# A change to a kernel

A Trainium2 kernel in Tile for eight cores. Each change is traced through the code before it is run; then its result is given, and at the end why.

## The inputs

From the reference program:

~~~python
kernel_name = 'mk_hybrid_d1_jaxref_r4_96247f'
~~~

The reference program's inputs, by name, type and shape, before any split over the cores:

~~~text
L0_attn_a_x: bfloat16 [16, 512, 256]
L0_attn_a_ln_gamma: bfloat16 [256]
L0_attn_a_ln_beta: bfloat16 [256]
L0_attn_a_Wq: bfloat16 [256, 256]
L0_attn_a_bq: bfloat16 [256]
L0_attn_a_Wk: bfloat16 [256, 256]
L0_attn_a_bk: bfloat16 [256]
L0_attn_a_Wv: bfloat16 [256, 256]
L0_attn_a_bv: bfloat16 [256]
L0_attn_a_Wo: bfloat16 [256, 256]
L0_attn_a_bo: bfloat16 [256]
L0_attn_b_Wq: bfloat16 [256, 256]
L0_attn_b_bq: bfloat16 [256]
L0_attn_b_Wk: bfloat16 [256, 256]
L0_attn_b_bk: bfloat16 [256]
L0_attn_b_Wv: bfloat16 [256, 256]
L0_attn_b_bv: bfloat16 [256]
L0_attn_b_Wo: bfloat16 [256, 256]
L0_attn_b_bo: bfloat16 [256]
L0_attn_b_pos_bias: bfloat16 [16, 1023]
L0_ffn_w_gate: bfloat16 [704, 256]
L0_ffn_w_up: bfloat16 [704, 256]
L0_ffn_w_down: bfloat16 [256, 704]
~~~

## The kernel

This version passes the check below. Parts that the changes do not touch are left out, as marked.

~~~python
import numpy as np
import ml_dtypes
import concourse.bass as bass
import concourse.tile as tile
from concourse import mybir
F32 = mybir.dt.float32
BF = mybir.dt.bfloat16
FP16 = mybir.dt.float16
U16 = mybir.dt.uint16
AF = mybir.ActivationFunctionType
ALU = mybir.AluOpType
AX = mybir.AxisListType
PSUM = bass.MemoryType.PSUM
D = 256
L = 512
# ... lines 16 to 18 left out
EPS = 1e-5
NEG = -1.0e9
PFX_A = "L0_attn_a_"
PFX_B = "L0_attn_b_"
# ... lines 23 to 26 left out
def _bf(a):
    return np.asarray(a, np.float32).astype(ml_dtypes.bfloat16)
def _consts():
    c = {}
    c["ident"] = _bf(np.eye(128))
    j64 = np.zeros((128, 64))
    for p in range(128):
        j64[p, 63 - p % 64] = 1.0
    c["j64"] = _bf(j64)
    neg = np.zeros((128, 2, 128))
    i64 = np.zeros((128, 64))
    for p in range(128):
        i64[p, p % 64] = 1.0
        for cc in range(2):
            neg[p, cc, : 64 * cc + p % 64] = NEG
    c["negm"] = _bf(neg.reshape(128, 256))
    c["i64"] = _bf(i64)
    dsel = np.zeros((128, 2, 4, 32))
    sel = np.zeros((128, 4, 2, 128))
    for q in range(4):
        for r in range(4):
            for cc in range(2):
                dsel[32 * r + 16, cc, q, cc * 16 + 4 * q + r] = 1.0
                sel[cc * 16 + 4 * q + r, q, cc, 32 * r : 32 * r + 16] = 1.0
    c["dsel"] = _bf(dsel.reshape(128, 256))
    c["sel"] = _bf(sel.reshape(128, 8 * 128))
    blk = np.zeros((128, 128))
    for p in range(128):
# ... lines 55 to 61 stand in the diff
    rope = np.concatenate([np.cos(fr).T[m], np.sin(fr).T[m]], axis=1).astype(np.float32)
# ... lines 63 to 87 stand in the diff
    nc = k.nc
# ... lines 89 to 159 stand in the diff
    return out
def prep_b(k, ins):
    nc, cp, sp = k.nc, k.const, k.prep
    k.wB = {}
    for n in ("Wq", "Wk", "Wv", "Wo"):
        t = sp.tile([128, 2, D], BF, name="rawB_" + n, tag="raw", bufs=4)
        src = ins[PFX_B + n]
        if n == "Wo":
            for kk in range(2):
                nc.sync.dma_start(
                    out=t[:, kk, :],
                    in_=src[:, :].rearrange("(b t) f -> t b f", t=16)[8 * kk : 8 * kk + 8],
                )
            tp = sp.tile([128, 2, 512], BF, name="padB_" + n, tag="wopad")
            nc.gpsimd.memset(tp[:], 0.0)
            for o in range(2):
                nc.gpsimd.tensor_copy(
                    tp[:, o, :].rearrange("p (h e) -> p h e", e=32)[:, :, 0:16], t[:, o, :].rearrange("p (h e) -> p h e", e=16)
                )
            nk = 4
        else:
            nc.sync.dma_start(out=t[:], in_=src[:, :].rearrange("(k p) f -> p k f", p=128))
            tp = sp.tile([128, 2, D], BF, name="permB_" + n, tag="perm")
            for o in range(2):
                nc.gpsimd.tensor_copy(tp[:, o, :].rearrange("p (t b) -> p t b", t=16), t[:, o, :].rearrange("p (b t) -> p t b", t=16))
            nk = 2
        pad = n in ("Wq", "Wk")
        wt = cp.tile([128, nk, 512 if pad else D], BF, name="wB_" + n)
        if pad:
            nc.gpsimd.memset(wt[:], 0.0)
# ... lines 190 to 196 stand in the diff
                    wt[:, kk, :].rearrange("p (h e) -> p h e", e=32)[:, :, 0:16], ps[:, kk, :].rearrange("p (h e) -> p h e", e=16)
                )
# ... lines 199 to 207 stand in the diff
    for i, n in enumerate(("bq", "bk")):
        pv = prow[:, i * 512 : (i + 1) * 512].rearrange("a (h e) -> a h e", e=32)
        nc.vector.tensor_copy(pv[:, :, 0:16], rows[:, i * D : (i + 1) * D].rearrange("a (h e) -> a h e", e=16))
        if n == "bk":
            nc.vector.memset(pv[:, :, 16:17], 1.0)
    k.bvB = cp.tile([1, D], BF, name="bvB")
    nc.sync.dma_start(out=k.bvB[:], in_=ins[PFX_B + "bv"][:].rearrange("(a f) -> a f", a=1))
# ... lines 215 to 221 stand in the diff
        t = cp.tile([128, 960], BF, name=f"T{c}")
        for g in range(2):
            src = bass.AP(base.tensor, base.offset + (4 * (c // 2) + c % 2 + 2 * g) * 1023, [[1, 64], [1, 960]])
            nc.sync.dma_start(out=t[64 * g : 64 * g + 64, :], in_=src)
        k.T.append(t)
def quant_w(k, src, P, C, N, nm):
    nc, sp = k.nc, k.prep
    nb = N // 16
    v = nc.vector
    ab = sp.tile([P, C, N], BF, name="qab" + nm)
    v.tensor_scalar(ab[:].bitcast(U16), src[:].bitcast(U16), 0x7FFF, None, ALU.bitwise_and)
    sc = sp.tile([P, C, nb], F32, name="qsc" + nm)
    v.tensor_reduce(sc[:], ab[:].rearrange("p c (b t) -> p c b t", t=16), AX.X, ALU.max)
    v.tensor_scalar(sc[:], sc[:], 1.0 / 6.0, 1e-12, ALU.mult, ALU.max)
    rs = sp.tile([P, C, nb], F32, name="qrs" + nm)
    v.reciprocal(rs[:], sc[:])
    v.tensor_scalar(rs[:], rs[:], 2.0**-14, None, ALU.mult)
    v.tensor_scalar(sc[:], sc[:], 2.0**14, None, ALU.mult)
    xs = sp.tile([P, C, N], FP16, name="qxs" + nm)
    out = sp.tile([P, C, N], BF, name="qout" + nm)
    for c in range(C):
        v.tensor_tensor(
            xs[:, c, :].rearrange("p (b t) -> p b t", t=16),
            src[:, c, :].rearrange("p (b t) -> p b t", t=16),
            rs[:, c, :].unsqueeze(2).to_broadcast([P, nb, 16]),
            ALU.mult,
        )
    q = ab[:].bitcast(U16)
    v.tensor_scalar(q, xs[:].bitcast(U16), -0.25, 1.0 / 512.0, ALU.add, ALU.mult)
    v.tensor_scalar(xs[:].bitcast(U16), q, 512.0, None, ALU.mult)
    for c in range(C):
        v.tensor_tensor(
            out[:, c, :].rearrange("p (t b) -> p b t", t=16),
            xs[:, c, :].rearrange("p (b t) -> p b t", t=16),
            sc[:, c, :].unsqueeze(2).to_broadcast([P, nb, 16]),
            ALU.mult,
        )
    return out
def load_ffn(k, ins):
    nc, sp = k.nc, k.prep
    pid = nc.sync.partition_id()
    k.rawgu = sp.tile([88, 2, D], BF, name="raw_gu")
    for w, n in enumerate(("gate", "up")):
        src = ins["L0_ffn_w_" + n][:, :].rearrange("(b c tt) f -> c tt b f", c=8, tt=2)
        for tt in range(2):
            nc.sync.dma_start(out=k.rawgu[tt * 44 : (tt + 1) * 44, w, :], in_=src[bass.ds(pid, 1), tt])
    k.rawd = sp.tile([32, 1, FF], BF, name="raw_d")
    src = ins["L0_ffn_w_down"][:, :].rearrange("(b c tt) f -> c tt b f", c=8, tt=2)
    for tt in range(2):
        nc.sync.dma_start(out=k.rawd[tt * 16 : (tt + 1) * 16, 0, :], in_=src[bass.ds(pid, 1), tt])
def prep_ffn(k):
    nc, cp, sp = k.nc, k.const, k.prep
# ... lines 274 to 282 stand in the diff
            o = w * 176 + kk * 88
            nc.tensor.transpose(ps[:, o : o + 88], qgu[:, w, kk * 128 : (kk + 1) * 128], k.ident[0:88, 0:88])
    for c in range(6):
        n = 128 if c < 5 else 64
# ... lines 287 to 296 stand in the diff
        inc = cc.remote_dma_broadcast_einops(k.wall[:], mine[:], remote_sem=recv, repeat="R p f -> S p R f")
        cc.wait_inc(recv, inc, acquire=[k.wall[:]])
def w_gu(k, w, kk, n0):
    o = w * 176 + kk * 88
    return k.wall[:, n0 // 88 : n0 // 88 + 4, o : o + 88]
def w_down(k, c, n):
    return k.wall[0:n, :, 352 + 32 * c : 384 + 32 * c]
# ... lines 304 to 316 stand in the diff
def transpose_in(k, src, xt, n0, eng):
    nc = k.nc
    n = src.shape[1]
# ... lines 320 to 326 stand in the diff
    else:
        nc.vector.tensor_copy(dst, ps[:])
def proj(k, xt, w, ch, name):
    nc = k.nc
    ps = mm_tile(k, [128, L], F32, name)
    for kk in range(2):
        nc.tensor.matmul(ps[:], lhsT=w[:, kk, ch * 128 : (ch + 1) * 128], rhs=xt[:, kk, :], start=kk == 0, stop=kk == 1)
    return ps
def proj_v(k, xt, wv, bv, vp):
    nc = k.nc
    for j in range(0, 4, 2):
        ps = mm_tile(k, [128, 2, D], F32, "pv")
        for jj in range(2):
            for kk in range(2):
                nc.tensor.matmul(
                    ps[:, jj, :],
                    lhsT=xt[:, kk, (j + jj) * 128 : (j + jj + 1) * 128],
                    rhs=wv[:, kk, :],
                    start=kk == 0,
                    stop=False,
                )
            nc.tensor.matmul(ps[:, jj, :], lhsT=k.ones[0:1, 0:128], rhs=bv[:], start=False, stop=True)
        nc.vector.tensor_copy(
            vp[:, j : j + 2, :].rearrange("p j (h e) -> p j h e", e=32)[:, :, :, 0:16],
            ps[:].rearrange("p j (h e) -> p j h e", e=16),
        )
def qk_a(k, st):
    nc = k.nc
    xt = st.xt
    q = k.work.tile([128, 2, L], BF, name="qA", tag="q")
    kt = k.work.tile([128, 4, 2, L], BF, name="kA", tag="k")
    kv = [kt[:, p] for p in range(4)]
    for ch in range(2):
        for i, n in enumerate(("Wq", "Wk")):
            p0 = proj(k, xt, k.wA[n], ch, "p0")
            t1 = k.work.tile([128, L], F32, name="rt1", tag="rt1")
            nc.vector.scalar_tensor_tensor(t1[:], p0[:], k.bA[:, 4 * i + ch : 4 * i + ch + 1], k.cosT, ALU.add, ALU.mult)
            p1 = proj(k, xt, k.wA[n + "r"], ch, "p1")
            t2 = k.work.tile([128, L], F32, name="rt2", tag="rt2")
            nc.vector.scalar_tensor_tensor(t2[:], p1[:], k.bA[:, 4 * i + 2 + ch : 4 * i + 3 + ch], k.sinT, ALU.add, ALU.mult)
            if n == "Wq":
                nc.gpsimd.tensor_tensor(q[:, ch, :], t1[:], t2[:], ALU.add)
            else:
                kr = k.work.tile([128, L], BF, name="kr", tag="kr")
# ... lines 371 to 377 stand in the diff
    xt = st.xt
    q = k.work.tile([128, 4, L], BF, name="qB", tag="q")
    kt = k.work.tile([128, 2, 4, L], BF, name="kB", tag="k")
    for c in range(4):
        p0 = mm_tile(k, [128, L], F32, "p0")
        for kk in range(2):
            nc.tensor.matmul(
                p0[:], lhsT=k.wB["Wq"][:, kk, c * 128 : (c + 1) * 128], rhs=xt[:, kk, :], start=kk == 0, stop=False, skip_group_check=True
# ... lines 386 to 399 stand in the diff
    nc = k.nc
    q0 = ih * HL
    if kind == "A":
        kc, qc = st.kv[2 * quad + p][:, ch], st.q[:, ch]
    else:
        kc, qc = st.kv[p][:, 2 * ch + quad], st.q[:, 2 * ch + quad]
    for c in range(2):
        for x in range(2):
            rows = slice(64 * x, 64 * x + 64)
            nc.tensor.matmul(
                s[64 * c : 64 * c + 64, x, i0:HL],
                lhsT=kc[rows, jb * 128 + 64 * c : jb * 128 + 64 * c + 64],
                rhs=qc[rows, q0 + i0 : q0 + HL],
                start=True,
                stop=kind == "A" and jb // 2 != ih,
                tile_position=(64 * x, 64 * c),
            )
    if kind == "A" and jb // 2 != ih:
        return
    for c in range(2):
        for x in range(2):
            rows = slice(64 * x, 64 * x + 64)
            if kind == "A":
                lhsT, rhs, w = k.i64[rows, :], k.negm[rows, 128 * c : 128 * c + 128], 128
            else:
                x0 = 448 - 128 * jb - 64 * c + q0
                lhsT, rhs, w = k.j64[rows, :], k.T[2 * (2 * ch + quad) + p][rows, x0 : x0 + HL], HL
            nc.tensor.matmul(
                s[64 * c : 64 * c + 64, x, i0 : i0 + w], lhsT=lhsT, rhs=rhs, start=False, stop=True, tile_position=(64 * x, 64 * c)
            )
def attention(k, kind, st, vp, ih):
    nc = k.nc
    nj = 2 * ih + 2 if kind == "A" else 4
    ob = k.work.tile([128, 4, HL], BF, name="ob", tag="ob")
    def pv(o, pt, ch, jb, i0):
        for quad in range(2):
            for r in range(4):
                h = ch * 8 + (4 * (r // 2) + 2 * quad + r % 2 if kind == "A" else 4 * quad + r)
                nc.tensor.matmul(
                    o[32 * r : 32 * r + 32, quad, i0:HL],
                    lhsT=vp[:, jb, 32 * h : 32 * h + 32],
                    rhs=pt[:, 4 * quad + r, i0:HL],
# ... lines 442 to 444 left out
                    skip_group_check=True,
                )
        if jb == nj - 1:
            nc.scalar.copy(ob[:, 2 * ch : 2 * ch + 2, :], o[:])
            if ch == 1:
                st.done[ih] = ob
    for ch in range(2):
        o = k.po.tile([128, 2, HL], F32, name="o")
        for jb in range(nj):
            i0 = max(0, jb * 128 - ih * HL) if kind == "A" else 0
            pt = k.ppool.tile([128, 8, HL], BF, name="pt")
            for quad in range(2):
                for p in range(2):
# ... lines 458 to 464 stand in the diff
                    k.pvq.append(lambda o=o, pt=pt, c=ch, j=jb, z=i0: pv(o, pt, c, j, z))
                yield
# ... lines 467 to 474 stand in the diff
    for c in range(2):
        for q in range(4):
            nc.tensor.matmul(den[:], lhsT=k.dsel[:, c, q, :], rhs=ob[:, q, c * 128 : (c + 1) * 128], start=n == 0, stop=n == 7)
            n += 1
# ... lines 479 to 484 stand in the diff
        for q in range(2):
            for c in range(2):
                nc.tensor.matmul(
# ... lines 488 to 500 stand in the diff
            nc.tensor.matmul(ps[:, i, :], lhsT=on[:, q, i * 128 : (i + 1) * 128], rhs=wo[:, q, :], start=q == 0, stop=False)
        nc.tensor.matmul(ps[:, i, :], lhsT=k.ones[0:1, 0:128], rhs=bo[:], start=False, stop=True)
# ... lines 503 to 533 stand in the diff
    st.res = k.resid.tile([128, 4, D], F32, name="resA", tag="r")
    for i in range(4):
        g.tensor_scalar(
            st.res[:, i, :].rearrange("p (t b) -> p t b", t=16),
            xin[:, i, :].rearrange("p (b t) -> p t b", t=16),
            r1[:, i : i + 1],
            nm[:, i : i + 1],
            ALU.mult,
            ALU.add,
        )
# ... lines 544 to 563 stand in the diff
    qp = k.qpool
    ab = qp.tile([128, n, width], BF, name="ab" + nm)
    nc.vector.tensor_scalar(ab[:].bitcast(U16), src[:].bitcast(U16), 0x7FFF, None, ALU.bitwise_and)
    wdt = width
    while wdt > nb:
        hf = wdt // 2
        nc.vector.tensor_tensor(ab[:, :, 0:hf], ab[:, :, 0:hf], ab[:, :, hf:wdt], ALU.max)
        wdt = hf
    sc = qp.tile([128, n, nb], F32, name="sc" + nm)
    nc.vector.tensor_scalar(sc[:], ab[:, :, 0:nb], post / 6.0, 1e-12, ALU.mult, ALU.max)
    rs = qp.tile([128, n, nb], F32, name="rs" + nm)
    nc.vector.reciprocal(rs[:], sc[:])
    rsb = qp.tile([128, n, nb], BF, name="rsb" + nm)
    nc.vector.tensor_scalar(rsb[:], rs[:], post * 2.0**-14, None, ALU.mult)
    scb = qp.tile([128, n, nb], BF, name="scb" + nm)
    nc.vector.tensor_scalar(scb[:], sc[:], 2.0**14, None, ALU.mult)
    xs = src[:].bitcast(FP16)
    def v4(t):
        return t.rearrange("p n (t b) -> p n t b", t=16)
    def bc(t):
        return t[:].unsqueeze(2).to_broadcast([128, n, 16, nb])
# ... lines 585 to 607 stand in the diff
            if tail:
                g = k.ps.tile([128, 2, L], F32, name="s")[:, 0, 0:352]
            else:
                g = mm_tile(k, [128, 352], F32, "g")[:, :]
            u = mm_tile(k, [128, 352], F32, "u")[:, :]
            for w, ps in ((0, g), (1, u)):
                for kk in range(2):
                    nc.tensor.matmul(
                        ps, lhsT=xt[:, kk, ii * 128 : (ii + 1) * 128], rhs=w_gu(k, w, kk, n0), start=kk == 0, stop=kk == 1
                    )
            if tail:
                sg = k.work.tile([128, 352], BF, name="sgt", tag="sg")
                nc.scalar.activation(sg[:], g, AF.Silu)
            else:
                th = k.work.tile([128, 352], F32, name="th", tag="th")
                nc.scalar.activation(th[:], g, AF.Tanh, scale=0.5)
# ... lines 624 to 669 stand in the diff
    k.tc, k.nc = tc, nc
    x = ins["L0_attn_a_x"]
# ... lines 672 to 678 stand in the diff
        tc.tile_pool(name="qpool", bufs=2) as k.qpool,
        tc.tile_pool(name="ps", bufs=2, space=PSUM) as k.ps,
        tc.tile_pool(name="po", bufs=1, space=PSUM) as k.po,
# ... lines 682 to 704 stand in the diff
            return t
        def epi_a(b, ih):
            if ih == 0:
                stage(b, "x1")
            yield from epilogue(k, st[b], ih, k.woA, k.boA, st[b].res, st[b].x1)
        def epi_b(b, ih):
            if ih == 0:
                stage(b, "x3")
            yield from epilogue(k, st[b], ih, k.wB["Wo"], k.boB, st[b].x2, st[b].x3)
        def ffn1(b, ih):
            if ih == 0:
                stage(b, "x2")
# ... lines 717 to 723 stand in the diff
                    d[:].rearrange("p (t b) -> p t b", t=16),
# ... lines 725 to 749 stand in the diff
        mine = obf[:, a:b, :].rearrange("p i f -> p (i f)")
        return cc.remote_dma_broadcast_einops(every[n][:, :, :], mine, remote_sem=sem, repeat="R p f -> S p R f")
    def store(n):
        a, b = spans[n]
        for r in range(8):
            eng = nc.sync if r % 2 == 0 else nc.scalar
            eng.dma_start(out=o[r, :, a:b, :], in_=every[n][:, r, :].rearrange("p (i f) -> p i f", f=D))
    with tc.collective(replica_groups=[list(range(8))], shared_outs=[e[:, :, :] for e in every], sems=2) as cc:
        s0, s1 = cc.sems
        inc0 = send(cc, 0, s0)
        last()
        cc.wait_inc(s0, inc0, acquire=[every[0][:, :, :]])
        store(0)
        inc1 = send(cc, 1, s1)
        cc.wait_inc(s1, inc1, acquire=[every[1][:, :, :]])
        store(1)
~~~

## The check

Each version is built for the chip and then run in the instruction-level simulator with its race detector on. The run must end, and the outputs must be finite and agree with the reference within bounds. A version can fail by a data race, a semaphore race, a deadlock, NaN or inf, wrong values, a read of memory that it has not written, or a refusal by the build. The simulator fills memory that was never written with NaN and refuses most reads of bytes that still belong to an earlier tile. Tile gives a tile its slot at its first write; tiles of one tag take their slots in the order in which the code first writes them, while other ready work may be reordered; a deadlock over slots is found when the kernel is built. The race detector takes semaphore waits and drains, with what follows from them, as order. Queue order serves between TensorE's matmuls and transposes, except in the row-tile case below; on another engine it does not order a compute instruction's write after an earlier compute instruction's read, whatever the distance. It also counts as data races, when nothing orders them, two engines on one PSUM bank and 32-partition quadrant, reads included; two matmuls from different row tiles of one tiling mode into one bank and quadrant; and two Pool instructions in which different Q7 cores both read or both write the same 16 partitions, the cores being counted from each operand's start partition. A wait on an engine's compute instruction covers its earlier compute instructions. Most reads of SBUF or PSUM bytes last written under another tensor's name are refused, padding included.

## Change 1, to the kernel above

~~~diff
--- before.py
+++ after.py
@@ -55,7 +55,7 @@
         if p % 32 < 16:
             blk[p, p // 32 * 32 + 16] = -STAND_BETA * 4.0
     c["blk"] = _bf(blk)
-    c["ones"] = _bf(np.ones((128, L)))
+    c["ones"] = _bf(np.ones((128, 128)))
     inv = 1.0 / 10000.0 ** (np.arange(0, 16, 2, dtype=np.float32) / 16)
     fr = np.arange(L, dtype=np.float32)[:, None] * inv[None, :].astype(np.float32)
     m = (np.arange(128) % 16) // 2
@@ -63,25 +63,38 @@
     p = np.arange(128)
     masks = [(p // 16) % 4 == e for e in range(4)] + [(p // 32) % 2 == e for e in range(2)]
     masks = np.stack(masks, axis=1).astype(np.float32)
-    c["f32c"] = np.concatenate([rope, masks, -0.5 * np.ones((128, 4), np.float32)], axis=1)
+    c["rope"] = rope
+    c["small"] = np.concatenate([masks, -0.5 * np.ones((128, 4), np.float32)], axis=1)
     return c
 class Ctx:
     pass
 def load_consts(k):
     nc, cp = k.nc, k.const
     cs = _consts()
-    for name, arr in cs.items():
-        d = nc.inline_tensor(arr, name="cst_" + name)
-        t = cp.tile(list(arr.shape), F32 if arr.dtype == np.float32 else BF, name="c_" + name)
-        nc.scalar.dma_start(out=t[:], in_=d[:, :])
-        setattr(k, name, t)
-    k.dsel = k.dsel[:].rearrange("p (c q m) -> p c q m", c=2, q=4)
-    k.sel = k.sel[:].rearrange("p (q c m) -> p q c m", q=4, c=2)
-    k.cosT = k.f32c[:, 0:L]
-    k.sinT = k.f32c[:, L : 2 * L]
-    k.mA = [k.f32c[:, 2 * L + e : 2 * L + e + 1] for e in range(4)]
-    k.mB = [k.f32c[:, 2 * L + 4 + e : 2 * L + 5 + e] for e in range(2)]
-    k.mhalf = k.f32c[:, 2 * L + 6 : 2 * L + 10]
+    first = ("ident", "ones")
+    later = ("i64", "negm", "j64", "dsel", "sel", "blk")
+    for group, names in (("c0", first), ("c1", later)):
+        arr = np.concatenate([cs[n] for n in names], axis=1)
+        d = nc.inline_tensor(arr, name="cst_" + group)
+        t = cp.tile(list(arr.shape), BF, name=group)
+        k.loads[group] = lambda t=t, d=d: nc.scalar.dma_start(out=t[:], in_=d[:, :])
+        o = 0
+        for n in names:
+            w = cs[n].shape[1]
+            setattr(k, n, t[:, o : o + w])
+            o += w
+    for n in ("rope", "small"):
+        d = nc.inline_tensor(cs[n], name="cst_" + n)
+        t = cp.tile(list(cs[n].shape), F32, name=n)
+        k.loads[n] = lambda t=t, d=d: nc.scalar.dma_start(out=t[:], in_=d[:, :])
+        setattr(k, n, t)
+    k.dsel = k.dsel.rearrange("p (c q m) -> p c q m", c=2, q=4)
+    k.sel = k.sel.rearrange("p (q c m) -> p q c m", q=4, c=2)
+    k.cosT = k.rope[:, 0:L]
+    k.sinT = k.rope[:, L : 2 * L]
+    k.mA = [k.small[:, e : e + 1] for e in range(4)]
+    k.mB = [k.small[:, 4 + e : 5 + e] for e in range(2)]
+    k.mhalf = k.small[:, 6:10]
 def mm_tile(k, shape, dt, name):
     return k.pmm.tile(shape, dt, name=name, tag="mm")
 def row_to_col(k, dst_ap, row_ap):
@@ -89,71 +102,66 @@
     n = row_ap.shape[1] // 128
     ps = mm_tile(k, [128, n], F32, "r2c")
     for i in range(n):
-        nc.tensor.matmul(ps[:, i : i + 1], lhsT=row_ap[:, i * 128 : (i + 1) * 128], rhs=k.one32[:], start=True, stop=True)
+        nc.tensor.matmul(
+            ps[:, i : i + 1], lhsT=row_ap[:, i * 128 : (i + 1) * 128], rhs=k.ones[0:1, 0:1], start=True, stop=True
+        )
     nc.vector.tensor_copy(dst_ap, ps[:, :])
 def prep_a(k, ins):
     nc, cp, sp = k.nc, k.const, k.prep
-    w = {}
-    for n in ("Wq", "Wk", "Wv"):
-        t = sp.tile([128, 2, D], BF, name="raw_" + n, tag="raw", bufs=4)
-        nc.sync.dma_start(out=t[:], in_=ins[PFX_A + n][:, :].rearrange("(k p) o -> p k o", p=128))
-        w[n] = t
-    gam = sp.tile([128, 2], BF, name="gam")
-    bet = sp.tile([128, 2], BF, name="bet")
-    rows = sp.tile([1, 4 * D], BF, name="rowsA", tag="rows")
-    nc.scalar.dma_start(out=gam[:], in_=ins[PFX_A + "ln_gamma"][:].rearrange("(k p) -> p k", p=128))
-    nc.scalar.dma_start(out=bet[:], in_=ins[PFX_A + "ln_beta"][:].rearrange("(k p) -> p k", p=128))
-    for i, n in enumerate(("bq", "bk", "bv", "bo")):
-        nc.scalar.dma_start(out=rows[:, i * D : (i + 1) * D], in_=ins[PFX_A + n][:].rearrange("(a f) -> a f", a=1))
-    gam32 = sp.tile([128, 2], F32, name="gam32")
-    nc.vector.tensor_copy(gam32[:], gam[:])
-    k.one32 = cp.tile([1, 1], F32, name="one32")
-    nc.vector.memset(k.one32[:], 1.0)
     k.wA = {}
     for n in ("Wq", "Wk", "Wv"):
-        t = cp.tile([128, 2, D], BF, name="wA_" + n)
-        for kk in range(2):
-            if n == "Wq":
-                nc.vector.tensor_scalar(t[:, kk, :], w[n][:, kk, :], gam32[:, kk : kk + 1], 0.25, ALU.mult, ALU.mult)
-            else:
-                nc.vector.tensor_scalar(t[:, kk, :], w[n][:, kk, :], gam32[:, kk : kk + 1], None, ALU.mult)
-        k.wA[n] = t
-        if n != "Wv":
-            r = cp.tile([128, 2, D], BF, name="wAr_" + n)
-            tv = t[:].rearrange("p k (m two) -> p k m two", two=2)
-            rv = r[:].rearrange("p k (m two) -> p k m two", two=2)
-            nc.scalar.mul(rv[:, :, :, 0], tv[:, :, :, 1], -1.0)
-            nc.scalar.copy(rv[:, :, :, 1], tv[:, :, :, 0])
-            k.wA[n + "r"] = r
-    brow = sp.tile([1, 4 * D], F32, name="browA", tag="brow")
+        k.wA[n] = cp.tile([128, 2, D], BF, name="wA_" + n)
+    k.brow = sp.tile([1, 8, 128], BF, name="browA", tag="browA")
     k.bvA = cp.tile([1, D], BF, name="bvA")
-    for i, n in enumerate(("Wq", "Wk", "Wv")):
-        ps = mm_tile(k, [1, D], F32, "brow")
-        for kk in range(2):
-            nc.tensor.matmul(ps[:], lhsT=bet[:, kk : kk + 1], rhs=w[n][:, kk, :], start=kk == 0, stop=kk == 1)
-        if n == "Wv":
-            nc.vector.tensor_tensor(k.bvA[:], ps[:], rows[:, 2 * D : 3 * D], ALU.add)
-        else:
-            dst = brow[:, 2 * i * D : (2 * i + 1) * D]
-            rot = brow[:, (2 * i + 1) * D : (2 * i + 2) * D].rearrange("a (m two) -> a m two", two=2)
-            nc.vector.tensor_tensor(dst, ps[:], rows[:, i * D : (i + 1) * D], ALU.add)
-            if n == "Wq":
-                nc.vector.tensor_scalar(dst, dst, 0.25, None, ALU.mult)
-            dv = dst.rearrange("a (m two) -> a m two", two=2)
-            nc.vector.tensor_scalar(rot[:, :, 0], dv[:, :, 1], -1.0, None, ALU.mult)
-            nc.vector.tensor_copy(rot[:, :, 1], dv[:, :, 0])
-    k.bA = cp.tile([128, 8], F32, name="bA")
-    row_to_col(k, k.bA[:], brow[:, :])
+    k.gam = cp.tile([128, D], BF, name="gam")
+    k.bet = cp.tile([128, D], BF, name="bet")
+    def ld_w(n):
+        nc.sync.dma_start(out=k.wA[n][:], in_=ins[PFX_A + n][:, :].rearrange("(k p) o -> p k o", p=128))
+    def ld_row(dst, n):
+        nc.sync.dma_start(out=dst, in_=ins[PFX_A + n][:].rearrange("(a f) -> a f", a=1))
+    def ld_bcast(dst, n):
+        src = ins[PFX_A + n][:]
+        nc.scalar.dma_start(out=dst[:], in_=bass.AP(src.tensor, src.offset, [[0, 128], [1, D]]))
+    k.loads["small"]()
+    ld_bcast(k.gam, "ln_gamma")
+    ld_bcast(k.bet, "ln_beta")
+    k.loads["c0"]()
+    k.loads["rope"]()
+    for i, n in enumerate(("q", "k")):
+        ld_w("W" + n)
+        ld_row(k.brow[:, 4 * i : 4 * i + 2, :].rearrange("a c f -> a (c f)"), "b" + n)
+    ld_w("Wv")
+    ld_row(k.bvA[:], "bv")
+    k.loads["c1"]()
+def bias_a(k):
+    nc = k.nc
+    for n in ("Wq", "Wk"):
+        t = k.wA[n]
+        r = k.const.tile([128, 2, D], BF, name="wAr_" + n)
+        tv = t[:].rearrange("p k (m two) -> p k m two", two=2)
+        rv = r[:].rearrange("p k (m two) -> p k m two", two=2)
+        nc.scalar.mul(rv[:, :, :, 0], tv[:, :, :, 1], -1.0)
+        nc.gpsimd.tensor_copy(rv[:, :, :, 1], tv[:, :, :, 0])
+        k.wA[n + "r"] = r
+    v = k.brow[:].rearrange("a (i j c) (m two) -> a i j (c m) two", i=2, j=2, two=2)
+    nc.vector.tensor_scalar(v[:, :, 1, :, 0], v[:, :, 0, :, 1], -1.0, None, ALU.mult)
+    nc.vector.tensor_copy(v[:, :, 1, :, 1], v[:, :, 0, :, 0])
+    k.bA = k.const.tile([128, 8], F32, name="bA")
+    row_to_col(k, k.bA[:], k.brow[:].rearrange("a c f -> a (c f)"))
+def prep_wo(k, ins):
+    nc, cp, sp = k.nc, k.const, k.prep
     wo = sp.tile([128, 4, D], BF, name="raw_Wo", tag="wopad")
     nc.gpsimd.memset(wo[:], 0.0)
     src = ins[PFX_A + "Wo"][:, :].rearrange("(c x u p d) o -> x p d c u o", c=2, x=2, u=2, p=2)
     for r in range(4):
         for c in range(2):
             nc.sync.dma_start(out=wo[32 * r : 32 * r + 16, 2 * c : 2 * c + 2, :], in_=src[r // 2, r % 2][:, c])
+    bo = sp.tile([1, D], BF, name="rowboA")
+    nc.sync.dma_start(out=bo[:], in_=ins[PFX_A + "bo"][:].rearrange("(a f) -> a f", a=1))
     k.woA = cp.tile([128, 4, D], BF, name="woA")
     for q in range(4):
-        nc.scalar.copy(k.woA[:, q, :].rearrange("p (t b) -> p t b", t=16), wo[:, q, :].rearrange("p (b t) -> p t b", t=16))
-    k.boA = perm_row(k, "A", rows[:, 3 * D : 4 * D])
+        nc.gpsimd.tensor_copy(k.woA[:, q, :].rearrange("p (t b) -> p t b", t=16), wo[:, q, :].rearrange("p (b t) -> p t b", t=16))
+    k.boA = perm_row(k, "A", bo[:])
 def perm_row(k, tagn, row):
     out = k.const.tile([1, D], BF, name="bo" + tagn)
     k.nc.vector.tensor_copy(out[:].rearrange("a (t b) -> a t b", t=16), row.rearrange("a (b t) -> a t b", t=16))
@@ -190,7 +198,7 @@
         ps = mm_tile(k, [128, nk, D], BF, "wBt")
         for kk in range(nk):
             for o in range(2):
-                nc.tensor.transpose(ps[:, kk, o * 128 : (o + 1) * 128], tp[:, o, kk * 128 : (kk + 1) * 128], k.ident[:])
+                nc.tensor.transpose(ps[:, kk, o * 128 : (o + 1) * 128], tp[:, o, kk * 128 : (kk + 1) * 128], k.ident)
         if pad:
             for kk in range(2):
                 nc.vector.tensor_copy(
@@ -199,9 +207,9 @@
         else:
             nc.vector.tensor_copy(wt[:], ps[:])
         k.wB[n] = wt
-        yield
+        yield 0.4, 0.4, 1.0
     rows = sp.tile([1, 3 * D], BF, name="rowsB", tag="rowsB")
-    prow = sp.tile([1, 4 * D], F32, name="prowB", tag="brow")
+    prow = sp.tile([1, 4 * D], BF, name="prowB", tag="browB")
     nc.vector.memset(prow[:], 0.0)
     for i, n in enumerate(("bq", "bk", "bo")):
         nc.sync.dma_start(out=rows[:, i * D : (i + 1) * D], in_=ins[PFX_B + n][:].rearrange("(a f) -> a f", a=1))
@@ -215,7 +223,7 @@
     k.bB = cp.tile([128, 8], F32, name="bB")
     row_to_col(k, k.bB[:], prow[:, :])
     k.boB = perm_row(k, "B", rows[:, 2 * D : 3 * D])
-    yield
+    yield 0.4, 0.4, 1.0
     base = ins[PFX_B + "pos_bias"][:, :]
     k.T = []
     for c in range(8):
@@ -274,9 +282,9 @@
     mine = sp.tile([128, 544], BF, name="wmine")
     nc.gpsimd.memset(mine[:, 512:544], 0.0)
     qgu = quant_w(k, k.rawgu, 88, 2, D, "gu")
-    yield
+    yield 0.4, 0.4, 1.0
     qd = quant_w(k, k.rawd, 32, 1, FF, "d")
-    yield
+    yield 0.4, 0.4, 1.0
     ps = mm_tile(k, [128, 544], BF, "wt")
     for w in range(2):
         for kk in range(2):
@@ -287,10 +295,10 @@
         nc.tensor.transpose(ps[0:n, 352 + 32 * c : 384 + 32 * c], qd[:, 0, c * 128 : c * 128 + n], k.ident[0:32, 0:32])
     nc.scalar.copy(mine[:, 0:512], ps[:, 0:512])
     nc.scalar.copy(mine[0:64, 512:544], ps[0:64, 512:544])
-    yield
+    yield 0.4, 0.4, 1.0
     k.wall = cp.tile([128, 8, 544], BF, name="wall")
     share_weights(k, mine)
-    yield
+    yield 0.4, 0.4, 1.0
 def share_weights(k, mine):
     with k.tc.collective(replica_groups=[list(range(8))], shared_outs=[k.wall[:]], sems=1) as cc:
         (recv,) = cc.sems
@@ -304,13 +312,13 @@
 def ln_stats(k, tiles):
     nc = k.nc
     n = len(tiles)
-    st = k.small.tile([128, n, 6], F32, name="bnst")
-    mv = k.small.tile([128, n, 2], F32, name="bnmv")
+    st = k.sm.tile([128, n, 6], F32, name="bnst")
+    mv = k.sm.tile([128, n, 2], F32, name="bnmv")
     for i in range(n):
         nc.vector.bn_stats(st[:, i, :], tiles[i])
         nc.vector.bn_aggr(mv[:, i, :], st[:, i, :])
-    ve = k.small.tile([128, n], F32, name="bnve")
-    rstd = k.small.tile([128, n], F32, name="bnrs")
+    ve = k.sm.tile([128, n], F32, name="bnve")
+    rstd = k.sm.tile([128, n], F32, name="bnrs")
     nc.gpsimd.tensor_scalar(ve[:], mv[:, :, 1], EPS, None, ALU.add)
     nc.gpsimd.tensor_tensor(rstd[:], ve[:], k.mhalf[:, 0:n], ALU.pow)
     return mv, rstd
@@ -320,7 +328,7 @@
     ps = mm_tile(k, [128, 2, n * 128], BF, "tin")
     for i in range(n):
         for kk in range(2):
-            nc.tensor.transpose(ps[:, kk, i * 128 : (i + 1) * 128], src[:, i, kk * 128 : (kk + 1) * 128], k.ident[:])
+            nc.tensor.transpose(ps[:, kk, i * 128 : (i + 1) * 128], src[:, i, kk * 128 : (kk + 1) * 128], k.ident)
     dst = xt[:, :, n0 * 128 : (n0 + n) * 128]
     if eng == "act":
         nc.scalar.copy(dst, ps[:])
@@ -371,7 +379,7 @@
                 nc.gpsimd.tensor_tensor(kr[:], t1[:], t2[:], ALU.add)
                 for p in range(4):
                     nc.vector.tensor_scalar(kv[p][:, ch, :], kr[:], k.mA[p], None, ALU.mult)
-            yield
+            yield 0.9, 1.4, 0.0
     st.q, st.kv = q, kv
 def qk_b(k, st):
     nc = k.nc
@@ -386,14 +394,15 @@
             )
         sq = k.work.tile([128, L], BF, name="sq", tag="sq")
         nc.scalar.activation(sq[:], p0[:], AF.Square, bias=k.bB[:, c : c + 1])
-        nc.tensor.matmul(p0[:], lhsT=k.blk[:], rhs=sq[:], start=False, stop=True, skip_group_check=True)
-        nc.vector.tensor_scalar(q[:, c, :], p0[:], k.bB[:, c : c + 1], 0.25, ALU.add, ALU.mult)
         p1 = proj(k, xt, k.wB["Wk"], c, "p1")
         kr = k.work.tile([128, L], BF, name="kr", tag="kr")
         nc.scalar.activation(kr[:], p1[:], AF.Identity, bias=k.bB[:, 4 + c : 5 + c])
         for p in range(2):
             nc.vector.tensor_scalar(kt[:, p, c, :], kr[:], k.mB[p], None, ALU.mult)
-        yield
+        yield 0.9, 0.0, 0.6
+        nc.tensor.matmul(p0[:], lhsT=k.blk, rhs=sq[:], start=False, stop=True, skip_group_check=True)
+        nc.vector.tensor_scalar(q[:, c, :], p0[:], k.bB[:, c : c + 1], 0.25, ALU.add, ALU.mult)
+        yield 0.3, 0.4, 0.0
     st.q, st.kv = q, [kt[:, p] for p in range(2)]
 HL = L // 2
 def scores(k, kind, st, s, ch, jb, ih, i0, quad, p):
@@ -458,7 +467,7 @@
                     s = k.ps.tile([128, 2, L], F32, name="s")
                     scores(k, kind, st, s, ch, jb, ih, i0, quad, p)
                     b = 4 * quad + p
-                    nc.scalar.activation(pt[:, b : b + 3 : 2, i0:HL], s[:, :, i0:HL], AF.Exp)
+                    nc.scalar.activation(pt[:, b : b + 3 : 2, i0:HL], s[:, :, i0:HL], AF.Exp, scale=0.25 if kind == "A" else 1.0)
                 if quad == 0 and k.pvq:
                     k.pvq.pop(0)()
                 if quad == 1:
@@ -467,8 +476,10 @@
 def flush(k):
     while k.pvq:
         k.pvq.pop(0)()
-def normalise(k, st, ih):
-    nc = k.nc
+def epilogue(k, st, ih, wo, bo, res, dst):
+    nc = k.nc
+    while st.done[ih] is None:
+        yield None
     ob = st.done[ih]
     den = mm_tile(k, [32, 128], F32, "den")
     n = 0
@@ -479,6 +490,7 @@
     rdb = k.work.tile([32, 128], BF, name="rdb", tag="rdb")
     with nc.allow_low_precision("bf16 softmax normaliser"):
         nc.vector.reciprocal(rdb[:], den[:])
+    yield 0.5, 0.9, 0.4
     on = k.work.tile([128, 4, HL], BF, name="on", tag="on")
     for ch in range(2):
         rb = mm_tile(k, [128, 2, HL], F32, "rb")
@@ -488,13 +500,7 @@
                     rb[:, q, c * 128 : (c + 1) * 128], lhsT=k.sel[0:32, 2 * ch + q, c, :], rhs=rdb[:], start=True, stop=True
                 )
         nc.vector.tensor_tensor(on[:, 2 * ch : 2 * ch + 2, :], ob[:, 2 * ch : 2 * ch + 2, :], rb[:], ALU.mult)
-    return on
-def epilogue(k, st, ih, wo, bo, res, dst):
-    nc = k.nc
-    while st.done[ih] is None:
-        yield
-    on = normalise(k, st, ih)
-    yield
+    yield 0.5, 1.2, 0.3
     ps = mm_tile(k, [128, 2, D], F32, "op")
     for i in range(2):
         for q in range(4):
@@ -503,31 +509,40 @@
     sl = slice(2 * ih, 2 * ih + 2)
     nc.vector.tensor_tensor(dst[:, sl, :], ps[:], res[:, sl, :], ALU.add)
     st.done[ih] = None
-    yield
 def pro_a(k, b, st):
     nc = k.nc
     xin = k.xin[b]
-    mv, rstd = ln_stats(k, [xin[:, i, :] for i in range(4)])
-    t = k.small.tile([128, 4], F32, name="lt")
-    r12 = k.small.tile([128, 4], F32, name="lr12")
-    r1 = k.small.tile([128, 4], F32, name="lr1")
-    nm = k.small.tile([128, 4], F32, name="lnm")
     g = nc.gpsimd
-    g.tensor_tensor(t[:], rstd[:], rstd[:], ALU.mult)
-    g.tensor_tensor(t[:], t[:], mv[:, :, 1], ALU.mult)
-    g.tensor_scalar(t[:], t[:], EPS, None, ALU.add)
+    sts = k.sm.tile([128, 4, 6], F32, name="bnst")
+    mv = k.sm.tile([128, 4, 2], F32, name="bnmv")
+    for i in range(4):
+        nc.vector.bn_stats(sts[:, i, :], xin[:, i, :])
+        nc.vector.bn_aggr(mv[:, i, :], sts[:, i, :])
+    t = k.sm.tile([128, 4], F32, name="lt")
+    r12 = k.sm.tile([128, 4], F32, name="lr12")
+    g.tensor_scalar(t[:], mv[:, :, 1], 1.0 + EPS, EPS * EPS, ALU.mult, ALU.add)
     g.tensor_tensor(r12[:], t[:], k.mhalf, ALU.pow)
-    g.tensor_tensor(r12[:], r12[:], rstd[:], ALU.mult)
+    xg = k.resid.tile([128, 4, D], F32, name="xgA", tag="r")
     xh = k.work.tile([128, 4, D], BF, name="xhA", tag="xh")
     for i in range(4):
-        nc.vector.tensor_scalar(xh[:, i, :], xin[:, i, :], mv[:, i, 0:1], r12[:, i : i + 1], ALU.subtract, ALU.mult)
-    yield
+        nc.vector.scalar_tensor_tensor(xg[:, i, :], xin[:, i, :], mv[:, i, 0:1], k.gam[:], ALU.subtract, ALU.mult)
+    for i in range(4):
+        nc.vector.scalar_tensor_tensor(xh[:, i, :], xg[:, i, :], r12[:, i : i + 1], k.bet[:], ALU.mult, ALU.add)
+    yield 0.0, 5.0, 1.5
     st.xt = k.work.tile([128, 2, L], BF, name="xtA", tag="xt")
     transpose_in(k, xh, st.xt, 0, "act")
-    yield
+    if b == 0:
+        bias_a(k)
+    yield 0.5, 0.0, 1.3
     yield from qk_a(k, st)
     proj_v(k, st.xt, k.wA["Wv"], k.bvA, k.vp[b])
-    yield
+    yield 1.0, 1.2, 0.2
+    ve = k.sm.tile([128, 4], F32, name="lve")
+    rstd = k.sm.tile([128, 4], F32, name="lrs")
+    r1 = k.sm.tile([128, 4], F32, name="lr1")
+    nm = k.sm.tile([128, 4], F32, name="lnm")
+    g.tensor_scalar(ve[:], mv[:, :, 1], EPS, None, ALU.add)
+    g.tensor_tensor(rstd[:], ve[:], k.mhalf, ALU.pow)
     g.tensor_scalar(r1[:], rstd[:], 1.0, None, ALU.add)
     g.tensor_tensor(nm[:], mv[:, :, 0], rstd[:], ALU.mult)
     g.tensor_scalar(nm[:], nm[:], -1.0, None, ALU.mult)
@@ -544,20 +559,24 @@
 def ln_perm(k, x, ih, nm):
     nc = k.nc
     mv, rstd = ln_stats(k, [x[:, 2 * ih + i, :] for i in range(2)])
-    xh = k.work.tile([128, 2, D], BF, name="xh" + nm, tag="xh2")
+    xh = k.work.tile([128, 2, D], BF, name="xh" + nm, tag="xh" + nm)
     for i in range(2):
         nc.vector.tensor_scalar(xh[:, i, :], x[:, 2 * ih + i, :], mv[:, i, 0:1], rstd[:, i : i + 1], ALU.subtract, ALU.mult)
     return xh
 def pro_b(k, b, st):
+    while not st.x2done[0]:
+        yield None
     st.xt = k.work.tile([128, 2, L], BF, name="xtB", tag="xt")
     for ih in range(2):
+        while not st.x2done[ih]:
+            yield None
         xh = ln_perm(k, st.x2, ih, "B")
-        yield
+        yield 0.0, 1.5, 1.6
         transpose_in(k, xh, st.xt, 2 * ih, "dve")
-        yield
+        yield 0.25, 0.3, 0.4
     yield from qk_b(k, st)
     proj_v(k, st.xt, k.wB["Wv"], k.bvB, k.vp[b])
-    yield
+    yield 1.0, 1.2, 0.0
 def quant_act(k, src, n, width, nm, post=1.0):
     nc = k.nc
     nb = width // 16
@@ -585,23 +604,16 @@
     nc.vector.tensor_tensor(v4(xs), v4(src[:]), bc(rsb), ALU.mult)
     nc.vector.tensor_scalar(src[:].bitcast(U16), src[:].bitcast(U16), MAGIC, MAGIC, ALU.add, ALU.subtract)
     xq = ab
-    for i in range(n):
-        nc.gpsimd.tensor_tensor(
-            xq[:, i, :].rearrange("p (t b) -> p t b", t=16),
-            xs[:, i, :].rearrange("p (t b) -> p t b", t=16),
-            scb[:, i, :].unsqueeze(1).to_broadcast([128, 16, nb]),
-            ALU.mult,
-        )
+    nc.vector.tensor_tensor(v4(xq[:]), v4(xs), bc(scb), ALU.mult)
     return xq
 def ffn_gen(k, x, ih, emit, tail=False):
     nc = k.nc
     xh = ln_perm(k, x, ih, "F")
-    yield
     xq = quant_act(k, xh, 2, D, "x")
-    yield
+    yield 0.7, 4.2, 1.8
     xt = k.work.tile([128, 2, HL], BF, name="xtF", tag="xtf")
     transpose_in(k, xq, xt, 0, "dve")
-    yield
+    yield 0.25, 0.35, 0.4
     h = k.qpool.tile([128, 2, FF], BF, name="h")
     for ii in range(2):
         for n0 in range(0, FF, 352):
@@ -624,46 +636,34 @@
                 sg = k.work.tile([128, 352], F32, name="sg", tag="sg")
                 nc.vector.scalar_tensor_tensor(sg[:], th[:], 1.0, g, ALU.add, ALU.mult)
             nc.vector.tensor_tensor(h[:, ii, n0 : n0 + 352], sg[:], u, ALU.mult)
-            yield
+            if ii == 0 or n0 == 0:
+                yield 0.65, 0.5 if tail else 0.9, 0.0
     hq = quant_act(k, h, 2, FF, "h", post=1.0 if tail else 0.5)
-    yield
+    yield 0.65, 4.8, 0.8
+    hts = []
     for ii in range(2):
         ps = mm_tile(k, [128, 6, 128], BF, "ht")
         for c in range(6):
             n = 128 if c < 5 else 64
-            nc.tensor.transpose(ps[0:n, c, :], hq[:, ii, c * 128 : c * 128 + n], k.ident[:])
-        ht = k.work.tile([128, 6, 128], BF, name="htT", tag="ht")
+            nc.tensor.transpose(ps[0:n, c, :], hq[:, ii, c * 128 : c * 128 + n], k.ident)
+        ht = k.work.tile([128, 6, 128], BF, name="htT", tag="ht", bufs=4)
         nc.scalar.copy(ht[:, 0:5, :], ps[:, 0:5, :])
         nc.scalar.copy(ht[0:64, 5, :], ps[0:64, 5, :])
-        yield
+        hts.append(ht)
+        yield 0.4, 0.0, 0.8 * ii
+    for ii, ht in enumerate(hts):
         d = mm_tile(k, [128, D], F32, "dn")
         for c in range(6):
             n = 128 if c < 5 else 64
             nc.tensor.matmul(d[:], lhsT=ht[0:n, c, :], rhs=w_down(k, c, n), start=c == 0, stop=c == 5)
         emit(2 * ih + ii, d)
-        yield
+        yield 0.7, 0.35, 0.0
 def run(gen):
     for _ in gen:
         pass
 def chain(*gens):
     for g in gens:
         yield from g
-def merge(main, n_main, other, n_other):
-    i = j = 0
-    live = True
-    for _ in main:
-        i += 1
-        while live and j * n_main < i * n_other:
-            try:
-                next(other)
-                j += 1
-            except StopIteration:
-                live = False
-    if live:
-        k = 0
-        for _ in other:
-            k += 1
-            assert k < 1000
 def kernel(tc, ins, outs):
     nc = tc.nc
     k = Ctx()
@@ -672,7 +672,7 @@
     with (
         tc.tile_pool(name="const", bufs=1) as k.const,
         tc.tile_pool(name="prep", bufs=1) as k.prep,
-        tc.tile_pool(name="small", bufs=3) as k.small,
+        tc.tile_pool(name="sm", bufs=3) as k.sm,
         tc.tile_pool(name="work", bufs=2) as k.work,
         tc.tile_pool(name="resid", bufs=5) as k.resid,
         tc.tile_pool(name="ppool", bufs=3) as k.ppool,
@@ -682,23 +682,27 @@
         tc.tile_pool(name="pmm", bufs=3, space=PSUM) as k.pmm,
     ):
         k.pvq = []
+        k.loads = {}
         k.xin = []
         for b in range(2):
-            t = k.const.tile([128, 4, D], BF, name=f"xin{b}")
-            nc.sync.dma_start(out=t[:], in_=x[b].rearrange("(i p) f -> p i f", p=128))
-            k.xin.append(t)
+            k.xin.append(k.const.tile([128, 4, D], BF, name=f"xin{b}"))
         load_consts(k)
+        def ld_x(b):
+            nc.sync.dma_start(out=k.xin[b][:], in_=x[b].rearrange("(i p) f -> p i f", p=128))
+        ld_x(0)
+        prep_a(k, ins)
+        ld_x(1)
+        load_ffn(k, ins)
         k.vp = []
         for b in range(2):
             t = k.const.tile([128, 4, 512], BF, name=f"vp{b}")
             nc.gpsimd.memset(t[:], 1.0)
             k.vp.append(t)
-        prep_a(k, ins)
-        load_ffn(k, ins)
         obf = k.const.tile([128, 8, D], BF, name="obf")
         st = [Ctx(), Ctx()]
         for s_ in st:
             s_.done = [None, None]
+            s_.x2done = [False, False]
         def stage(b, name):
             t = k.resid.tile([128, 4, D], F32, name=name, tag="r")
             setattr(st[b], name, t)
@@ -717,7 +721,8 @@
             def emit(i, d):
                 nc.vector.tensor_tensor(st[b].x2[:, i, :], d[:], st[b].x1[:, i, :], ALU.add)
             yield from ffn_gen(k, st[b].x1, ih, emit)
-        def ffn2(b, ih, tail=False):
+            st[b].x2done[ih] = True
+        def ffn2(b, ih):
             def emit(i, d):
                 nc.vector.tensor_tensor(
                     obf[:, 4 * b + i, :].rearrange("p (b t) -> p t b", t=16),
@@ -725,25 +730,94 @@
                     st[b].x3[:, i, :].rearrange("p (t b) -> p t b", t=16),
                     ALU.add,
                 )
-            yield from ffn_gen(k, st[b].x3, ih, emit, tail)
+            yield from ffn_gen(k, st[b].x3, ih, emit, b == 1 and ih == 1)
         def att(kind, b, ih):
             return attention(k, kind, st[b], k.vp[b], ih)
-        run(pro_a(k, 0, st[0]))
-        merge(att("A", 0, 0), 8, pro_a(k, 1, st[1]), 10)
-        merge(att("A", 0, 1), 16, chain(prep_ffn(k), epi_a(0, 0), prep_b(k, ins)), 14)
-        merge(att("A", 1, 0), 8, chain(epi_a(0, 1), ffn1(0, 0)), 16)
-        merge(att("A", 1, 1), 16, chain(ffn1(0, 1), pro_b(k, 0, st[0])), 22)
-        merge(att("B", 0, 0), 16, chain(epi_a(1, 0), epi_a(1, 1), ffn1(1, 0)), 20)
-        merge(att("B", 0, 1), 16, chain(ffn1(1, 1), pro_b(k, 1, st[1])), 22)
-        merge(att("B", 1, 0), 16, chain(epi_b(0, 0), epi_b(0, 1), ffn2(0, 0)), 20)
-        merge(att("B", 1, 1), 16, chain(ffn2(0, 1), epi_b(1, 0), ffn2(1, 0)), 30)
-        flush(k)
-        run(epi_b(1, 1))
-        gather(k, outs, obf, lambda: run(ffn2(1, 1, True)))
+        def half(epi, ffn, b, ih):
+            return chain(epi(b, ih), ffn(b, ih))
+        fa = [[Stream(half(epi_a, ffn1, b, ih), True) for ih in range(2)] for b in range(2)]
+        fb = [[Stream(half(epi_b, ffn2, b, ih), True) for ih in range(2)] for b in range(2)]
+        pb = [Stream(pro_b(k, b, st[b])) for b in range(2)]
+        prep = Stream(chain(prep_ffn(k), prep_b(k, ins)))
+        pa1 = Stream(pro_a(k, 1, st[1]))
+        with tc.manual_schedule(engines={mybir.EngineType.PE}):
+            run(pro_a(k, 0, st[0]))
+            prep_wo(k, ins)
+            sched = Sched(
+                k,
+                [
+                    (att("A", 0, 0), ()),
+                    (att("A", 0, 1), ()),
+                    (att("A", 1, 0), (pa1,)),
+                    (att("A", 1, 1), ()),
+                    (att("B", 0, 0), (prep, pb[0])),
+                    (att("B", 0, 1), ()),
+                    (att("B", 1, 0), (pb[1],)),
+                    (att("B", 1, 1), ()),
+                ],
+                [pa1, prep, *fa[0], pb[0], *fa[1], pb[1], *fb[0], *fb[1]],
+            )
+            sched.run()
+            flush(k)
+            sched.finish(fb[0])
+        gather(k, outs, obf, lambda: sched.finish(fb[1]))
+class Stream:
+    def __init__(self, gen, limited=False):
+        self.gen, self.limited = gen, limited
+        self.ready, self.done = 0.0, False
+class Sched:
+    MAIN_PE, MAIN_ACT = 0.65, 0.96
+    def __init__(self, k, mains, streams):
+        self.k, self.mains, self.streams = k, mains, streams
+        self.pe = self.dve = self.act = 0.0
+    def eligible(self):
+        out, limited = [], 0
+        for s in self.streams:
+            if s.done:
+                continue
+            if s.limited:
+                limited += 1
+                if limited > 2:
+                    continue
+            out.append(s)
+        return out
+    def step(self, s):
+        self.pe = max(self.pe, s.ready)
+        try:
+            r = next(s.gen)
+        except StopIteration:
+            s.done = True
+            return True
+        if r is None:
+            s.ready = self.pe + 0.5
+            return False
+        pe, dve, extra = r
+        self.pe += pe
+        if dve:
+            self.dve = max(self.pe, self.dve) + dve
+            s.ready = self.dve + extra
+        else:
+            s.ready = self.pe + extra
+        return True
+    def finish(self, needs):
+        idle = 0
+        while not all(s.done for s in needs):
+            s = min(self.eligible(), key=lambda s: s.ready)
+            idle = 0 if self.step(s) else idle + 1
+            assert idle < 100, "streams blocked"
+    def run(self):
+        for main, needs in self.mains:
+            self.finish(needs)
+            for _ in main:
+                self.pe = max(self.pe + self.MAIN_PE, self.act - self.MAIN_ACT)
+                self.act = max(self.act, self.pe) + self.MAIN_ACT
+                for s in self.eligible():
+                    if s.ready <= self.pe:
+                        self.step(s)
 def gather(k, outs, obf, last):
     nc, tc = k.nc, k.tc
     o = outs[0][:, :, :].rearrange("a (i p) f -> (a i) p f", p=128).rearrange("(r i) p f -> r p i f", r=8)
-    spans = ((0, 6), (6, 8))
+    spans = ((0, 4), (4, 8))
     every = [nc.dram_tensor(f"every{n}", [128, 8, (b - a) * D], BF) for n, (a, b) in enumerate(spans)]
     def send(cc, n, sem):
         a, b = spans[n]
~~~

### Trace

1. Hunks in order.
 - `ones` shrinks to [128,128]. `f32c` splits into `rope` and `small`. Constants go into `c0`, `c1`, `rope`, `small`, with deferred loads.
 - `row_to_col` uses bf16 `ones`.
 - `prep_a` loads raw weights and broadcast `gam`/`bet`. `bias_a` and `prep_wo` are new.
 - `prowB` becomes bf16, and yields carry costs.
 - Pool `small` becomes `sm`.
 - `qk_b` holds PSUM tile `p0` over a yield. Exp gains `scale=0.25` for A.
 - `epilogue` absorbs `normalise`. `pro_a` is rewritten with `xgA` in tag `r`. `xh` tags split.
 - `quant_act` moves its last multiply to VectorE. `ht` gets 4 bufs.
 - `merge` is replaced by `Sched` under `manual_schedule` for PE. Gather spans become (0,4),(4,8).

2. Constants: who writes them before the first read? `c0` = ident 128 + ones 128 columns. `c1` = 64+256+64+256+1024+128 = 1792 columns. `prep_a` calls `loads["small"]`, `["c0"]`, `["rope"]`, `["c1"]`, all four groups. It runs before `pro_a(0)`. `mhalf` = `small[:, 6:10]`, after 4+2 masks. The lambdas bind `t=t, d=d`, so late binding does no harm. Printed uses of `ones` reach only column 128. `k.ident[0:88, 0:88]` slices an AP, which is legal. The pool is now `k.sm`, so `setattr(k, "small", t)` hits nothing.

3. Bias layout: `brow` is [1,8,128]. bq goes to rows 0:2 and bk to 4:6. In `v`, i,j,c = 2,2,2 and j=1 gives rows 2:4 and 6:8. The merge `(c m)` has c step 128 and m step 2 with count 64, so 128 = 64*2 and it is uniform. `qk_a` reads columns `4*i+ch` and `4*i+2+ch`, which agree. The flattened row is 1024 wide, n = 8. Both matmul operands are bf16; each column is a single matmul, so a `start` clearing the bank's bits loses no sum.

4. Values: does moving gamma, beta and 0.25 change the result? The old r12 is rstd/sqrt(var/(var+eps)+eps) = 1/sqrt(var(1+eps)+eps²), and the new line computes `1.0 + EPS`, `EPS * EPS`. Then xg=(x-mean)*gamma and xh=xg*r12+beta. The beta·W terms vanish from the bias because beta is in xh; `bvA` is plain bv. The 0.25 leaves both Wq and bq and returns in Exp. The mask becomes -2.5e8, still zero after exp. B keeps 0.25 in its own `q` line and has scale 1.0.

5. `wAr_` is written by ScalarE on even elements and Pool on odd ones. The elements are disjoint and Tile tracks the tile's accesses, so readers wait for both. Pool operands start at partition 0, so cores agree. `wo` is memset by Pool, then filled by DMA, then copied by Pool, all tracked dependencies.

6. `qk_b`: `p0` has its Wq matmuls and probably a bias matmul; then comes a yield, then the `blk` matmul with `start=False`. Could another stream clear its bits? `first_mm` clears only its own bank by the Trainium skill's PSUM page, and live tiles have separate banks. Slots: `mm` has 3; `p0` holds one, and a gate step needs g and u, two. Their release needs only ACT and VectorE work already emitted. No stream besides `pb` holds an `mm` tile over a yield, and `pb[1]` reaches its `qk_b` only after both halves of b=1's x2, past `pb[0]`, which was required before B(0,0). The ACT read of `p0` for `sq` precedes the `blk` matmul through `sq` itself.

7. Tag `r`, 5 slots. First writes: xg0, res0, xg1, then res1 and x1_0 in some order, x2_0, x1_1, x2_1, x3_0, x3_1. At x2_0 both xg are dead. At x1_1 at most res0, res1, x1_0, x2_0, x1_1 live, five. x2_1 needs res0 or x1_0 gone; fa01's epilogue ends res0 long before fa10's FFN reaches `emit`. At x3_0 res1 goes after fa11's epilogue: x2_0, x1_1, x2_1, x3_0 fit. x3_1 fits when x1_1 is gone.

8. Tag `ob`, 2 slots, with PE in fixed order: can a held `ob` block `o` (1 buf) and then PE? The copy of A(1,0) needs A(0,0)'s `ob`, whose readers are in fa00, emitted during A(0,1)'s 16 yields. B(0,0) ch 0 needs A(1,0)'s. `finish((prep, pb[0]))` forces fa00 and fa01 done, so fa10 and fa11 are inside the window of two, and B(0,0) ch 0 offers 8 more yields. B(1,0) comes after `pb[1]`, hence after all fa, with fb00 and fb01 eligible. B(1,1) needs B(0,1)'s, read by fb01. Every reader is emitted ahead.

9. Two limited streams at once: `on`, `rdb`, `xtf`, `h` and the quant tiles have 2 slots and each stream holds one. `ht` has 4 and each stream holds two. `bnmv` has 3: pro_a(1) keeps one, fa00 and fa01 take the others briefly.

10. Attribute order. fa00 precedes fa01 in the list and both have ready 0, so `stage(b, "x1")` runs before `st[b].x1` is taken. fa10 needs `st[1].res`: it enters only when fa00 (or fa01) is done. fa00 costs about 6.7 for the first FFN step and many more after; pa1 has 8 steps, by a rough estimate ending near 22 on the model clock, while fa00 starts near 9 and ends beyond 30. `k.wall` is assigned at prep's fourth step, ahead of fa00's gate matmuls. `pb[0]` comes after x2, by when `k.wB` is complete.

11. Blocked streams: is the last P·V of a block in `pvq` needed by a `finish`? `pb[1]` needs A(1,1)'s last one, popped early in B(0,0). `pb[0]` needs A(0,1)'s, popped in A(1,0). `finish(fb[0])` comes after `flush`. The idle counter rises by one per blocked poll of 0.5; a backlog near 15 with two blocked gives about 60, below 100.

12. `quant_act`: the 4-D form `v4(xs)` with `bc(scb)` matches the preceding VectorE multiply; `ab` was last read for `sc`, earlier on the same dependency chain. It involves no PSUM.

13. Gather: span 0 reads `obf[:, 0:4]`, written only by b=0, complete after `finish(fb[0])`. fb[1] writes 4:8, disjoint. `send(1)` follows `last()`. Each `store` follows its own `wait_inc` with `acquire`. The `tail` use of tag `s` comes after all scores.

14. Space: gam, bet +1 KiB, ht +3 KiB, xh split +2 KiB; removed are rowsA 2 KiB, 768 B of `ones`, and small rows. Growth is small.

15. Weighing: no fault follows. The riskiest new access is the late `blk` matmul on the held `p0` together with the PE order fixed by `manual_schedule`. It is closed by three `mm` slots against one held plus two transient, and by the `ob` readers, each of them emitted ahead (step 8). What remains is deadlock from slots or an unprinted detail; the forecast is a pass.

Verdict before the run: it passes the check (chance of passing: 76 in 100).

### Result

The version passed the check.

## Why change 1 passed

A near version read memory that it had not written, or went out of bounds:

~~~text
concourse.bass_interp.WorkerFailure: Worker process crashed during simulation: 5 (exit code 1), 6 (exit code 1)
Worker 5 raised RuntimeError: Attempt to read data for sbuf tensor obf_165 (id: 23) accessed memory that's partially uninitialized
(The other workers' errors are in this exception's `raised`, and on stderr.)
~~~

From that version to this one:

~~~diff
--- before.py
+++ after.py
@@ -818,5 +818,5 @@
     nc, tc = k.nc, k.tc
     o = outs[0][:, :, :].rearrange("a (i p) f -> (a i) p f", p=128).rearrange("(r i) p f -> r p i f", r=8)
-    spans = ((0, 6), (6, 8))
+    spans = ((0, 4), (4, 8))
     every = [nc.dram_tensor(f"every{n}", [128, 8, (b - a) * D], BF) for n, (a, b) in enumerate(spans)]
     def send(cc, n, sem):
~~~

The easiest place to break was the first send. The new schedule ends with `sched.finish(fb[0])`, and `gather` then issues `inc0 = send(cc, 0, s0)` before `last()`, which is `sched.finish(fb[1])`. Each FFN2 `emit` writes `obf[:, 4 * b + i, :]`, so `fb[0]` guarantees only rows 0 to 3; rows 4 to 7 belong to `fb[1]`. The line `spans = ((0, 4), (4, 8))` makes the first send read exactly rows 0:4, and the second, rows 4:8, comes after `last()`.

The near version differs only in `spans = ((0, 6), (6, 8))`. Its first send reads `obf[:, 0:6, :]`, including rows 4 and 5, which come from the b=1, ih=0 stream. The old kernel ran `ffn2(1, 0)` inside its last `merge` before `gather`, so six rows were ready there. With the new code nothing forces that stream to end before the send, and the message says that a read of `obf_165` was partially uninitialized. The rule comes from the message and the check: most reads of unwritten SBUF bytes are refused, this send's among them. The message names only the tensor, but the one differing line adds just rows 4 and 5 to what the first send reads, and the version without them there passed, so the unwritten bytes lie in those rows.

On a chip. No chip run of this version is shown, and a pass in the simulator leaves that open.

The trace in hindsight. Step 13 decided it: "span 0 reads `obf[:, 0:4]`, written only by b=0, complete after `finish(fb[0])`". The near run confirms what that guards. The closing step instead named the held `p0` as riskiest.

Step 7 is unproved, not false. Its list names ten tiles of tag `r`, which recounts correctly; but "at most res0, res1, x1_0, x2_0, x1_1 live, five" holds only by the scheduler's order, which it did not trace.

Steps 10 and 11 rest on estimated clocks ("near 22", "about 60"). Step 6 is wrong in one detail: it gives `p0` "probably a bias matmul", but the diff shows the Wq matmuls followed directly by the `Square` activation, and the bias enters through `bias=k.bB[:, c : c + 1]` and the later `tensor_scalar`. Its conclusion on the late `blk` matmul does not depend on that. The pass settles slots, attribute order and the idle count for this build.

To carry over. When a rewritten schedule changes which producers are finished before an early send, recount the rows that each finished stream writes against the slice that the send reads.
